# A change to a kernel

A Trainium2 kernel in raw Bass. Each change is traced through the code before it is run; then its result is given, and at the end why.

## The inputs

From the reference program:

~~~python
kernel_name = 'mk_vit_tower_postln_d1_tok_img1024_r4_8a078d'
~~~

The reference program's inputs, by name, type and shape:

~~~text
x: float32 [16, 3, 96, 96]
L0_tok_W: float32 [768, 256]
L0_attn_ln1_g: float32 [256]
L0_attn_ln1_b: float32 [256]
L0_attn_Wqkv: float32 [256, 768]
L0_attn_bqkv: float32 [768]
L0_attn_Wo: float32 [256, 256]
L0_attn_bo: float32 [256]
L0_attn_ln2_g: float32 [256]
L0_attn_ln2_b: float32 [256]
L0_attn_W1: float32 [256, 1024]
L0_attn_b1: float32 [1024]
L0_attn_W2: float32 [1024, 256]
L0_attn_b2: float32 [256]
L0_ffn_W1: float32 [8, 256, 1024]
L0_ffn_b1: float32 [8, 1024]
L0_ffn_W2: float32 [8, 1024, 256]
L0_ffn_b2: float32 [8, 256]
L0_ffn_Wr: float32 [256, 8]
L0_ffn_br: float32 [8]
~~~

## The kernel

This version passes the check below. Parts that the changes do not touch are left out, as marked.

~~~python
from contextlib import ExitStack
import numpy as np
import concourse.bass as bass
from concourse.bass import ds
from concourse import mybir
ALU = mybir.AluOpType
ACT = mybir.ActivationFunctionType
F32 = mybir.dt.float32
BF16 = mybir.dt.bfloat16
FP16 = mybir.dt.float16
I32 = mybir.dt.int32
AX = mybir.AxisListType.X
P = 128
IMGS, SEQ, D, H, HD = 16, 36, 256, 16, 16
TOK = IMGS * SEQ
KT = D // P
TILES = [(t, min(P, TOK - t)) for t in range(0, TOK, P)]
NT = len(TILES)
PATCH_K = 3 * 16 * 16 // P
F = 1024
FT = F // P
E = 8
PAIRS = IMGS // 2
EARLY_IMGS = 2 * P // SEQ // 2 * 2
HG = 2
HP = H // HG
PW = 2 * SEQ
VW = HG * HD
PARTS = ((0, 2 * P), (2 * P, TOK))
LATE = NT - 2
SL = 32
HALF = 64
PER = 2
LW = 96
CAP = PER * SL
KEPT = 2
GP = P // SL
FG = F // GP
FIXED = E * PER
SPARE = max(k + (TOK - k * CAP - k) // SL for k in range(1, E + 1) if TOK >= k * (CAP + 1))
RF = FIXED // GP
RD = -(-SPARE // GP)
NR = RF + RD
FIRST = 0
ASKED = [r for r in range(1, RF)] + [FIRST] + [r for r in range(RF, NR)]
BW = F + D
FAR = 4096.0
EXP_W = KT * F + FT * D
ROW_W = D + 2
EPS = 1e-5
ROUND = 2.0 ** 23
NEG = -1e30
def const_layout():
    at, out = 0, {}
    for name, w in (("ident", P), ("headmask", 4), ("cos", NT * HD), ("sin", NT * HD), ("before", P), ("ones", P),
                    ("vmask", D), ("causal", 8 * SEQ), ("id64", 64), ("tokno", NT),
                    ("earlier", (E + 1) * E), ("spareno", GP * RD * E), ("slotno", P), ("eidx", E), ("home", E),
                    ("away", E), ("owner", FIXED), ("part", 1)):
        out[name] = (at, at + w)
        at += w
    return out, at
def shape_constants():
# ... lines 63 to 65 left out
    def put(name, a):
        lo, hi = lay[name]
        c[:, lo:hi] = np.broadcast_to(a, (P,) + a.shape[1:]).reshape(P, hi - lo)
    put("ident", np.eye(P))
    put("headmask", ((p[:, None] % 64) // HD == np.arange(4)[None, :]).astype(np.float32))
    inv = 1.0 / 10000.0 ** (np.arange(0, HD, 2, dtype=np.float32) / np.float32(HD))
# ... lines 72 to 82 left out
    put("causal", np.tile(ca, (1, 8)))
# ... lines 84 to 96 left out
def tower(nc, xT_d, tokw_d, wqkv_d, wo_d, w1_d, w2_d, we_d, wr_d, rows_d, cols_d, eb_d, const_d, out_d):
    ctx = ExitStack()
    with ctx:
        def sb(name, shape, dt=F32):
            return ctx.enter_context(nc.sbuf_tensor(name, shape, dt))
        def sem(name):
            return ctx.enter_context(nc.semaphore(name))
        lay, cw = const_layout()
        const = sb("const", [P, cw])
        def cst(name):
            return const[:, lay[name][0]:lay[name][1]]
        ident = cst("ident")
        tok_dram = nc.dram_tensor("token_rows", [TOK + 1, ROW_W], F32, kind="Internal").ap()
        v_dram = nc.dram_tensor("v_scratch", [TOK, D], F32, kind="Internal").ap()
        RES = 2
# ... lines 112 to 114 left out
        def carve(n):
            at[0] += n
            assert at[0] <= (E - RES) * EXP_W
            return early[:, at[0] - n:at[0]]
# ... lines 119 to 139 left out
        pay = sb("pay", [P, NT, ROW_W])
        x2 = carve(NT * D).rearrange("p (i c) -> p i c", i=NT)
        nT = sb("nT", [P, KT, TOK])
        oT = nT
# ... lines 144 to 146 left out
        scr = sb("scr", [P, 6336 + 576 + 16])
        nrm = [x2, pay, pay]
        qk = scr[:, 0:1024].rearrange("p (b n) -> p b n", b=2)
        ropec = scr[:, 1024:2048].rearrange("p (b n) -> p b n", b=2)
# ... lines 151 to 153 left out
        QTW = TOK + 32
# ... lines 155 to 162 left out
        AW = NT * P // 2
# ... lines 164 to 198 left out
        score = [ctx.enter_context(nc.psum_tensor(f"bank{b}{b + 1}", [P, 1024], F32)) for b in (0, 2)]
        bank = [score[b // 2][:, (b % 2) * 512:(b % 2 + 1) * 512] for b in range(4)]
        bank45 = ctx.enter_context(nc.psum_tensor("bank45", [P, 1024], F32))
        bank += [bank45[:, 0:512], bank45[:, 512:1024]]
        bank67 = ctx.enter_context(nc.psum_tensor("bank67", [P, 1024], F32))
# ... lines 204 to 236 left out
        pT_mm = sem("pT_mm")
        pT_ready = sem("pT_ready")
        av_mm = sem("av_mm")
        oT_ready = sem("oT_ready")
        mid_ready = sem("mid_ready")
        wo_mm = sem("wo_mm")
# ... lines 243 to 286 left out
            def square_times(out):
                if y.shape[1] == 1:
                    link(eng.scalar_tensor_tensor(out=out, in0=y, scalar=y, in1=vh, op0=ALU.mult, op1=ALU.mult))
                else:
                    link(eng.tensor_tensor(a, y, y, ALU.mult))
                    link(eng.tensor_tensor(out, a, vh, ALU.mult))
# ... lines 293 to 300 left out
        def rounds_in_use(eng):
            eng.wait_ge(meta_ready, 2)
            return eng.value_load(metai[0:1, GP * RD:GP * RD + 1], min_val=RF, max_val=NR)
        def w1_of(e, g, k):
            at = e * EXP_W + (g * KT + k) * FG
            return we[:, at:at + FG]
        def w2_of(e, j):
            at = e * EXP_W + KT * F + j * D
            return we[:, at:at + D]
        flat = "p k n -> p (k n)"
        def spare_w2_of(i, j):
            at = spare_w2_at(i) + j * D
            return we[:, at:at + D]
# ... lines 314 to 316 left out
        def spare_w1_of(i, g, k):
            at = (g * KT + k) * FG
            for home in spare_homes[i]:
                if at < home.shape[-1]:
                    return home[:, at:at + FG]
                at -= home.shape[-1]
        def spare_w2_at(i):
            return i * EXP_W + (KT * F if i < 2 * GP - 2 else 0)
        def told_bank(q):
            return 4 if q == 1 else 5 if q < RF else 7
        def place(r, s):
            return s // PER + GP // PER * r if r < RF else (r - RF) % 2 * GP + s
        @block.sync
        def _(sp):
            for k in range(PATCH_K):
                sp.dma_start(xT[:, k, :], xT_d[:, k, :]).then_inc(xt_in[k], 16)
                sp.dma_start(tokw[:, k, :], tokw_d[:, k, :]).then_inc(xt_in[k], 16)
            sp.dma_start(const[:, :], const_d).then_inc(const_in, 16)
            sp.dma_start(cols[:, :], cols_d).then_inc(const_in, 16)
            sp.dma_start(rows[:, :], rows_d.broadcast_to((P, 5 * D + NT * E))).then_inc(rows_in, 16)
            sp.dma_start(wqkv[:, :, :], wqkv_d).then_inc(wqkv_in, 16)
            sp.dma_start(wo[:, :, :], wo_d).then_inc(mlp_in, 16)
            sp.dma_start(w1[:, :, :], w1_d).then_inc(mlp_in, 16)
            sp.dma_start(w2[:, :, :], w2_d).then_inc(mlp_in, 16)
            sp.dma_start(wr[:, :, 0:E], wr_d).then_inc(mlp_in, 16)
            sp.wait_ge(blank_ready, 1)
            sp.dma_start(tok_dram[0:1, :], blank[:, :]).then_inc(rows_out, 16)
            for i, (t0, n) in enumerate(TILES):
                sp.wait_ge(vt_ready, i + 1)
                sp.dma_start(v_dram[t0:t0 + n, :], vt[0:n, i, :]).then_inc(vt_out[i], 16)
                if i in (2, NT - 1):
                    part = 0 if i == 2 else 1
                    lo, hi = (0, EARLY_IMGS) if part == 0 else (EARLY_IMGS, IMGS)
                    for t in range(2) if part == 0 else range(2, NT):
                        sp.wait_ge(vt_out[t], 16)
                    for j in range(HG):
                        sp.dma_start(vrep[SEQ * j:SEQ * (j + 1), lo:hi, :],
                                     v_dram.rearrange("(i k) c -> k i c", k=SEQ)[:, lo:hi, :])\
                            .then_inc(vrep_in[part], 16)
            sp.wait_ge(bias_clear, 1)
            for q in (0, 2, 3):
                sp.dma_start(bias[q * SL:q * SL + E, :], eb_d).then_inc(bias_in, 16)
            sp.wait_ge(av_mm, PAIRS)
            for e in range(E - 1):
                sp.dma_start(we[:, e * EXP_W:(e + 1) * EXP_W], we_d[e]).then_inc(we_in[e], 16)
            sp.wait_ge(up_mm, 2 * FT)
            sp.wait_ge(hx_ready, NT)
            for e in range(E - 1, E):
                sp.dma_start(we[:, e * EXP_W:(e + 1) * EXP_W], we_d[e]).then_inc(we_in[e], 16)
            whole = TOK // P
            sp.wait_ge(pay_ready, 2)
            sp.dma_start(tok_dram[1:1 + whole * P, :].rearrange("(i p) c -> p i c", p=P), pay[:, 0:whole, :])\
                .then_inc(rows_out, 16)
            sp.dma_start(tok_dram[1 + whole * P:, :], pay[0:TOK - whole * P, whole, :]).then_inc(rows_out, 16)
            def owner(k):
                return sp.value_load(metai[0:1, k:k + 1], min_val=0, max_val=E - 1)
            def spare_up(k, e):
                i, lo = k % (2 * GP), 0
                for dst in spare_homes[i]:
                    n = dst.shape[-1]
                    sp.dma_start(dst, we_d[ds(e, 1), :, lo:lo + n].rearrange("o p c -> (o p) c"))\
                        .then_inc(spare_w1[i], 16)
                    lo += n
            def spare_down(k, e):
                at = spare_w2_at(k % (2 * GP))
                sp.dma_start(we[:, at:at + FT * D], we_d[ds(e, 1), :, KT * F:EXP_W].rearrange("o p c -> (o p) c"))\
                    .then_inc(spare_w2[k % (2 * GP)], 16)
            sp.wait_ge(meta_ready, 1)
            o = [owner(k) for k in range(4)]
            for k in range(KEPT):
                sp.wait_ge(spare_w1[k], 16 * len(spare_homes[k]))
            sp.wait_ge(up_slot[PER - 1], 1)
            spare_up(2, o[2])
            sp.wait_ge(up_slot[GP - 1], 1)
            spare_up(3, o[3])
            o += [owner(k) for k in (4, 5)]
            sp.wait_ge(up_slot[PER - 1], 2)
            spare_up(4, o[4])
            sp.wait_ge(up_slot[GP - 1], 2)
            spare_up(5, o[5])
            o += [owner(k) for k in (6, 7)]
            sp.wait_ge(round_mm, 1)
            spare_down(0, o[0])
            spare_down(1, o[1])
            sp.wait_ge(up_slot[PER - 1], 3)
            spare_up(6, o[6])
            sp.wait_ge(up_slot[GP - 1], 3)
            spare_up(7, o[7])
            sp.wait_ge(round_mm, 2)
            spare_down(2, o[2])
            spare_down(3, o[3])
            sp.wait_ge(up_slot[PER - 1], 4)
            spare_down(6, o[6])
            sp.wait_ge(up_slot[GP - 1], 4)
            spare_down(7, o[7])
            sp.wait_ge(round_mm, 3)
            spare_down(4, o[4])
            spare_down(5, o[5])
            n_rounds = rounds_in_use(sp)
            for r in range(RF + 2, NR):
                with sp.If(n_rounds > r):
                    for k in range(GP * (r - RF), GP * (r - RF + 1)):
                        e = owner(k)
                        if k % GP == 0:
                            sp.wait_ge(up_slot[GP - 1], r - 1)
                        spare_up(k, e)
                        if k % GP == 0:
                            sp.wait_ge(round_mm, r - 1)
                        spare_down(k, e)
        @block.tensor
        def _(pe):
            def transpose_tile(l, i):
                t0, n = TILES[i]
                b = bank[(1 if l == 2 else 5) + i % 2]
                pe.wait_ge(nrm_ready[l], i + 1)
                if i >= 2:
                    pe.wait_ge(nT_ready[l], i - 1)
                for k in range(KT):
                    last = pe.transpose(b[:, k * P:k * P + n], nrm[l][0:n, i, k * P:(k + 1) * P], ident[0:n, 0:n])
                last.then_inc(nT_mm[l], 1)
            def embed(i, k):
                t0, n = TILES[i]
                at = 0 if i < NT - 1 else HALF * (k % 2)
                step = 1 if i < NT - 1 else 2
                last = pe.matmul(bank[i][at:at + n, 0:D], xT[:, k, t0:t0 + n], tokw[:, k, :],
                                 start=(k < step), stop=(k >= PATCH_K - step))
                if k == PATCH_K - 1:
                    last.then_inc(tok_mm, 1)
            assert PATCH_K // 3 == 2
            for k in range(PATCH_K // 3):
                pe.wait_ge(xt_in[k], 32)
                for i in range(NT - 1):
                    embed(i, k)
            for k in range(PATCH_K // 3):
                embed(NT - 1, k)
            for i in range(NT):
                if i == NT - 1:
                    pe.wait_ge(const_in, 32)
                    transpose_tile(0, 0)
                for k in range(PATCH_K // 3, PATCH_K):
                    if i == 0:
                        pe.wait_ge(xt_in[k], 32)
                    embed(i, k)
            def project_qk(i):
                t0, n = TILES[i]
                pe.wait_ge(nT_ready[0], i + 1)
                if i == 0:
                    pe.wait_ge(wqkv_in, 16)
                if i < 2:
                    pe.wait_ge(res_ready, 2 * i + 2)
                if i >= 2:
                    pe.wait_ge(qk_ready, i - 1)
                    pe.wait_ge(vt_ready, i - 1)
                for k in range(KT):
                    last = pe.matmul(bank[2 * (i % 2)][0:n, :], nT[:, k, t0:t0 + n], wqkv[:, k, 0:2 * D],
                                     start=(k == 0), stop=(k == KT - 1))
                last.then_inc(qk_mm, 1)
            def project_v(i):
                t0, n = TILES[i]
                dst = bank[6 if i == NT - 1 else 2 * (i % 2) + 1]
                for k in range(KT):
                    last = pe.matmul(dst[0:n, 0:D], nT[:, k, t0:t0 + n], wqkv[:, k, 2 * D:3 * D],
                                     start=(k == 0), stop=(k == KT - 1))
                last.then_inc(v_mm, 1)
            def turn_qk(i):
                t0, n = TILES[i]
                pe.wait_ge(rope_ready, i + 1)
                if i == 0:
                    pe.wait_ge(res_ready, NT)
                else:
                    pe.wait_ge(qT_ready, i)
                    pe.wait_ge(km_ready, i)
                for j, dst in enumerate((bank[4][:, 0:P], bank[4][:, P:2 * P], bank[7][:, 0:P], bank[4][:, 2 * P:3 * P])):
                    last = pe.transpose(dst[:, 0:n], ropec[0:n, i % 2, j * P:(j + 1) * P], ident[0:n, 0:n])
                last.then_inc(qkT_mm, 1)
            transpose_tile(0, 1)
            for i in range(NT):
                project_qk(i)
                if i < NT - 1:
                    project_v(i)
                if i + 2 < NT:
                    transpose_tile(0, i + 2)
                if i >= 2:
                    turn_qk(i - 2)
            def scores(p):
                tiles = -(-min((2 * p + 1) * SEQ + 64, TOK) // P)
                pe.wait_ge(qT_ready, tiles)
                pe.wait_ge(km_ready, tiles)
                if p == 0:
                    pe.wait_ge(mask_ready, 2)
                    pe.wait_ge(qk_ready, NT)
                    pe.wait_ge(vt_ready, NT - 1)
                if p == PAIRS - 1:
                    pe.wait_ge(qpad_ready, 1)
                if p >= 2:
                    pe.wait_ge(dif_ready, p - 1)
                for half in range(2):
                    r = slice(64 * half, 64 * half + 64)
                    for im in range(2):
                        pe.matmul(bank[2 * (p % 2) + half][64 * im:64 * im + 64, 0:8 * SEQ], id64[r, :], caus[r, :],
                                  start=True, stop=False, skip_group_check=True)
                for t in range(KT):
                    for half in range(2):
                        r = slice(64 * half, 64 * half + 64)
                        for im in range(2):
                            q0 = (2 * p + im) * SEQ
                            last = pe.matmul(bank[2 * (p % 2) + half][64 * im:64 * im + 64,
                                                                      t * 4 * SEQ:(t + 1) * 4 * SEQ],
                                             qT[r, t, q0:q0 + 64], km[r, t, :, q0:q0 + SEQ],
                                             start=False, stop=True, skip_group_check=True)
                last.then_inc(score_mm, 1)
            def turn_probs(p):
                pe.wait_ge(prob_ready, p + 1)
                if p >= 1:
                    pe.wait_ge(pT_ready, p)
                else:
                    pe.wait_ge(nT_ready[0], NT)
                    pe.wait_ge(qT_ready, NT)
                    pe.wait_ge(km_ready, NT)
                for g in range(HP):
                    last = pe.transpose(bank45[0:HG * SEQ, g * P:(g + 1) * P],
                                        prob[:, p % 2, g * HG * SEQ:(g + 1) * HG * SEQ], ident)
                last.then_inc(pT_mm, 1)
            def values(p):
                b = bank[6 + p % 2]
                pe.wait_ge(pT_ready, p + 1)
                pe.wait_ge(vb_ready, p + 1)
                if p == 0:
                    pe.wait_ge(vt_ready, NT)
                if p >= 2:
                    pe.wait_ge(oT_ready, p - 1)
                same = cst("vmask")[0:HG * SEQ, 0:VW]
                for t in range(KT):
                    for im in range(2):
                        for g in range(4):
                            pe.matmul(b[g * VW:(g + 1) * VW, t * PW + im * SEQ:t * PW + (im + 1) * SEQ],
                                      vb[0:HG * SEQ, 2 * p + im, 4 * t + g, :],
                                      pT[0:HG * SEQ, p % 2, 4 * t + g, im * SEQ:(im + 1) * SEQ],
                                      start=True, stop=True)
                    for g in range(4):
                        last = pe.matmul(b[g * VW:(g + 1) * VW, (KT + t) * PW:(KT + t + 1) * PW], same,
                                         pT[0:HG * SEQ, p % 2, 4 * t + g, :], start=True, stop=True)
                last.then_inc(av_mm, 1)
            def out_proj(i):
                t0, n = TILES[i]
                if i == 0:
                    pe.wait_ge(mlp_in, 64)
                    pe.wait_ge(dif_ready, PAIRS)
                if i == 3:
                    pe.wait_ge(pT_ready, PAIRS)
                pe.wait_ge(oT_ready, -(-(t0 + n) // (2 * SEQ)))
                for k in range(KT):
                    last = pe.matmul(bank[i][0:n, 0:D], oT[:, k, t0:t0 + n], wo[:, k, :],
                                     start=(k == 0), stop=(k == KT - 1))
                last.then_inc(wo_mm, 1)
            project_v(NT - 1)
            turn_qk(NT - 2)
            scores(0)
            scores(1)
            turn_qk(NT - 1)
            scores(2)
            turn_probs(0)
            for p in range(2, PAIRS):
                if p >= 3:
                    scores(p)
                turn_probs(p - 1)
                values(p - 2)
            values(PAIRS - 2)
            turn_probs(PAIRS - 1)
            out_proj(0)
            values(PAIRS - 1)
            for i in range(1, NT):
                out_proj(i)
            pe.wait_ge(oT_ready, PAIRS)
            transpose_tile(1, 0)
            transpose_tile(1, 1)
            for s, (h0, h1) in enumerate(PARTS):
                pe.wait_ge(nT_ready[1], -(-h1 // P))
                for j in range(FT):
                    q = s * FT + j
                    if q < 4:
                        pe.wait_ge(x2_ready, q + 1)
                    if FT - 1 - LATE <= q < FT - 1:
                        transpose_tile(1, NT - FT + 1 + q)
                    if q >= 4:
                        pe.wait_ge(hid_ready, q - 3)
                    for k in range(KT):
                        last = pe.matmul(bank[q % 4][:, 0:h1 - h0], w1[:, k, j * P:(j + 1) * P],
                                         nT[:, k, h0:h1], start=(k == 0), stop=(k == KT - 1))
                    last.then_inc(up_mm, 1)
            for i, (t0, n) in enumerate(TILES):
                pe.wait_ge(hid_ready, FT if t0 + n <= PARTS[0][1] else 2 * FT)
                if i == 0:
                    pe.wait_ge(x2_ready, NT)
                if i == 1:
                    pe.wait_ge(nT_ready[1], NT)
                if i == NT - 1:
                    pe.wait_ge(rows_in, 16)
                    pe.wait_ge(wide_ready, 1)
                    pe.matmul(bank[3][:, 0:NT * LW].rearrange("p (i e) -> p i e", e=LW)[:, :, 0:E], cst("ones")[0:1, :],
                              rows[0:1, 5 * D:].rearrange("p (i e) -> p i e", e=E),
                              start=True, stop=False, skip_group_check=True)
                for j in range(FT):
                    at = 0 if i < NT - 1 else HALF * (j % 2)
                    step = 1 if i < NT - 1 else 2
                    last = pe.matmul(bank[(4 + i) % 8][at:at + n, 0:D], hidT[:, j, t0:t0 + n], w2[:, j, :],
                                     start=(j < step), stop=(j >= FT - step))
                last.then_inc(down_mm, 1)
            def logits(i):
                t0, n = TILES[i]
                pe.wait_ge(nT_ready[2], i + 1)
                for k in range(KT):
                    last = pe.matmul(bank[3][0:n, i * LW:(i + 1) * LW], nT[:, k, t0:t0 + n], wr[:, k, :],
                                     start=False, stop=(k == KT - 1), skip_group_check=True)
                return last
            def keep_busy(n):
                for _ in range(n):
                    pe.matmul(bank[7][:, 0:2 * P], ident, const[:, 0:2 * P], start=True, stop=True)
            transpose_tile(2, 0)
            for i in range(1, NT):
                if i == NT - 1:
                    logits(i - 1)
                    keep_busy(1)
                transpose_tile(2, i)
                if i < NT - 1:
                    logits(i - 1)
            last = logits(NT - 1)
            last.then_inc(logit_mm, 1)
            def up_bias(r, lo=0, hi=GP):
                for s in range(lo, hi):
                    if r:
                        pe.wait_ge(eh_ready[s], r)
                    for g in range(GP):
                        pe.matmul(bank[s][g * SL:(g + 1) * SL, 0:FG], mine[:, r * P + s * SL:r * P + (s + 1) * SL],
                                  biasb[:, g * FG:(g + 1) * FG], start=True, stop=False)
            pe.wait_ge(mine_ready, 1)
            pe.wait_ge(bias_split, 3)
            up_bias(0, 0, GP - 1)
            keep_busy(1)
            pe.wait_ge(onehot_ready, 1)
            pe.wait_ge(bf_ready, 3)
            pe.matmul(bank[4][:, 0:(NT + 1) * E], beforeb[:, :], onehotb[:, :, :].rearrange("p i e -> p (i e)"),
                      start=True, stop=False, skip_group_check=True)
            for j in range(NT):
                later = NT - j
                last = pe.matmul(bank[4][:, (j + 1) * E:(NT + 1) * E].rearrange("p (i e) -> p i e", e=E), onesb[:, :],
                                 onehotb[:, j:j + 1, :].broadcast_to((P, later, E)),
                                 start=False, stop=(j == NT - 1), skip_group_check=True)
            last.then_inc(rank_mm, 1)
            keep_busy(3)
            def number(q):
                pe.wait_ge(permb_ready, q + 1)
                dst = bank[told_bank(q)][:, 2 * P + q:2 * P + q + 1]
                for i, (t0, n) in enumerate(TILES):
                    last = pe.matmul(dst, permb[q % len(permb)][0:n, i, :], tokb[0:n, i:i + 1],
                                     start=(i == 0), stop=(i == NT - 1))
                last.then_inc(tid_mm, 1)
            def gather():
                for k in range(KT):
                    for i, (t0, n) in enumerate(TILES):
                        if k == 0 and i in (0, 2):
                            pe.wait_ge(perm_ready, 1 if i == 0 else 2)
                        last = pe.matmul(bank[6 + k][:, 0:P], pay[0:n, i, k * P:(k + 1) * P],
                                         perm[0:n, i, :], start=(i == 0), stop=(i == NT - 1))
                    last.then_inc(gather_mm, 1)
                    if k == 0:
                        number(0)
                number(1)
            def turn(r):
                pe.wait_ge(xr_in[r], 16)
                if r > 1:
                    pe.wait_ge(turn_ready, r - 1)
                for k in range(KT):
                    last = pe.transpose(bank[6][:, k * P:(k + 1) * P], xr[:, r, k * P:(k + 1) * P], ident)
                last.then_inc(turn_mm, 1)
            def up(r):
                for s in range(GP):
                    e = place(r, s)
                    if r < RF:
                        pe.wait_ge(we_in[e], 16)
                    else:
                        pe.wait_ge(spare_w1[e], 16 * len(spare_homes[e]) * ((r - RF) // 2 + 1))
                    for k in range(KT):
                        for g in range(GP):
                            last = pe.matmul(bank[s][g * SL:(g + 1) * SL, 0:FG],
                                             xeT[:, r % 2, k, s * SL:(s + 1) * SL],
                                             w1_of(e, g, k) if r < RF else spare_w1_of(e, g, k),
                                             start=False, stop=(k == KT - 1))
                    last.then_inc(up_slot[s], 1)
            def down(r):
                y = bank[4 + r % 2]
                if r >= 2:
                    pe.wait_ge(y_read, r - 1)
                for s in range(GP):
                    pe.matmul(y[s * SL:(s + 1) * SL, 0:D], mine[:, r * P + s * SL:r * P + (s + 1) * SL],
                              biasb[:, F:BW], start=True, stop=False)
                for j in range(FT):
                    for s in range(GP):
                        if j == 0:
                            if r >= RF:
                                pe.wait_ge(spare_w2[place(r, s)], 16 * ((r - RF) // 2 + 1))
                            pe.wait_ge(ehT_ready[s], r + 1)
                        last = pe.matmul(y[s * SL:(s + 1) * SL, 0:D], ehT[:, r % 2, s, j * SL:(j + 1) * SL],
                                         w2_of(place(r, s), j) if r < RF else spare_w2_of(place(r, s), j),
                                         start=False, stop=(j == FT - 1))
                last.then_inc(round_mm, 1)
            pe.wait_ge(shift_ready, 1)
            gather()
# ... lines 725 to 765 left out
        def _(v):
            count = [0]
            def link(ins):
                count[0] += 1
                ins.then_inc(dve, 1)
                v.wait_ge(dve, count[0])
            def mark(ins):
                count[0] += 1
                ins.then_inc(dve, 1)
            seen = [0]
            def stats(src, i):
                n = TILES[i][1]
                seen[0] += 1
                link(v.bn_stats(bst[0:n, i, :], src[0:n, i, :]))
                v.bn_aggr(mv[0:n, i, :], bst[0:n, i, :]).then_inc(stat_ready, 1)
            def normalise(l, src, lo, hi):
                v.wait_ge(stat_ready, seen[0])
                vh, y, a, b = (nw[:, j, lo:hi] for j in range(4))
                inverse_root(v, link, vh, y, a, b, mv[:, lo:hi, 1])
                for i in range(lo, hi):
                    n = TILES[i][1]
                    v.tensor_scalar(nrm[l][0:n, i, 0:D], src[0:n, i, :], mv[0:n, i, 0:1], nw[0:n, 1, i:i + 1],
                                    ALU.subtract, ALU.mult).then_inc(nrm_ready[l], 1)
            def empty_qk(i):
                n = TILES[i][1]
                v.wait_ge(qk_mm, i + 1)
                if i == 0:
                    v.wait_ge(rows_in, 16)
                if i >= 2:
                    v.wait_ge(ropec_ready, i - 1)
                v.tensor_tensor(qk[0:n, i % 2, :], bank[2 * (i % 2)][0:n, :], rows[0:n, 0:2 * D],
                                ALU.add).then_inc(qk_ready, 1)
            def empty_v(i):
                n = TILES[i][1]
                src = bank[6 if i == NT - 1 else 2 * (i % 2) + 1]
                v.wait_ge(v_mm, i + 1)
                v.tensor_tensor(vt[0:n, i, :], src[0:n, 0:D], rows[0:n, 2 * D:3 * D],
                                ALU.add).then_inc(vt_ready, 1)
            def rotate(i):
                n = TILES[i][1]
                v.wait_ge(qk_ready, i + 1)
                if i >= 2:
                    v.wait_ge(rope_ready, i - 1)
                q4 = qk[0:n, i % 2, :].rearrange("p (h a c) -> p h a c", a=2, c=HD // 2)
                s4 = ropes[0:n, i % 2, :].rearrange("p (h a c) -> p h a c", a=2, c=HD // 2)
                sn = cst("sin")[0:n, i * HD:(i + 1) * HD].rearrange("p (o a c) -> p o a c", o=1, a=2)
                for a in range(2):
                    last = v.tensor_tensor(s4[:, :, a, :], q4[:, :, 1 - a, :],
                                           sn[:, :, a, :].broadcast_to((n, 2 * H, HD // 2)), ALU.mult)
                last.then_inc(ropes_ready, 1)
            def mask_keys(i):
                t0, n = TILES[i]
                v.wait_ge(qkT_mm, i + 1)
                src = bank[7][:, 0:n].rearrange("p (o n) -> p o n", o=1).broadcast_to((P, 4, n))
                hm = cst("headmask").rearrange("p (h o) -> p h o", o=1).broadcast_to((P, 4, n))
                v.tensor_tensor(km[:, 0, :, t0:t0 + n], src, hm, ALU.mult).then_inc(km_ready, 1)
            link(v.memset(mv[:, :, :], 1.0))
            link(v.memset(onehotb[:, :, :], 0.0))
            for lo, hi in ((0, 1), (1, 3), (3, NT)):
                for i in range(lo, hi):
                    if i == NT - 1:
                        n = TILES[i][1]
                        v.wait_ge(half_ready, 1)
                        v.tensor_tensor(res[0:n, i, :], bank[i][0:n, 0:D], res[0:n, i, :], ALU.add).then_inc(res_ready, 1)
                    v.wait_ge(res_ready, i + 1)
                    stats(res, i)
                normalise(0, res, lo, hi)
            v.wait_ge(const_in, 32)
            for i in range(NT):
                empty_qk(i)
                if i < NT - 1:
                    empty_v(i)
                rotate(i)
                if i >= 2:
                    mask_keys(i - 2)
            empty_v(NT - 1)
            mask_keys(NT - 2)
            def soft_in(p):
                v.wait_ge(score_mm, p + 1)
                if p >= 2:
                    v.wait_ge(prob_ready, p - 1)
                s4 = score[p % 2][:, :].rearrange("p (b n) -> p b n", b=2)[:, :, 0:8 * SEQ]\
                    .rearrange("p b (h k) -> p b h k", k=SEQ)
                link(v.tensor_reduce(mx[:, p % 2, :].rearrange("p (b h) -> p b h", b=2), s4, AX, ALU.max))
                v.tensor_tensor(dif[:, p % 2, :].rearrange("p (b h k) -> p b h k", b=2, k=SEQ), s4,
                                mx[:, p % 2, :].rearrange("p (b h o) -> p b h o", b=2, o=1)
                                .broadcast_to((P, 2, 8, SEQ)), ALU.subtract).then_inc(dif_ready, 1)
            def soft_out(p):
                v.wait_ge(av_mm, p + 1)
                b = bank[6 + p % 2]
                link(v.reciprocal(rinv[:, p % 2, :], b[:, KT * PW:2 * KT * PW]))
                v.tensor_tensor(oT[:, :, p * PW:(p + 1) * PW], b[:, 0:KT * PW].rearrange("p (t n) -> p t n", t=KT),
                                rinv[:, p % 2, :].rearrange("p (t n) -> p t n", t=KT), ALU.mult).then_inc(oT_ready, 1)
            def add_x2(i):
                n = TILES[i][1]
                v.wait_ge(wo_mm, i + 1)
                v.wait_ge(mid_ready, i + 1)
                v.tensor_tensor(x2[0:n, i, :], bank[i][0:n, 0:D], mid[0:n, i, :], ALU.add).then_inc(x2_ready, 1)
                v.wait_ge(x2_ready, i + 1)
                stats(x2, i)
            soft_in(0)
            mask_keys(NT - 1)
            for p in range(1, PAIRS + 2):
                if p < PAIRS:
                    soft_in(p)
                if p == PAIRS + 1:
                    add_x2(0)
                if p >= 2:
                    soft_out(p - 2)
            add_x2(1)
            normalise(1, x2, 0, 2)
            for i in range(2, NT):
                add_x2(i)
            normalise(1, x2, 2, NT)
            v.wait_ge(bias_in, 16 * 3)
            link(v.tensor_copy(biasb[:, :], bias[:, :]))
            for lo in (2 * SL, 3 * SL):
                link(v.tensor_tensor(bias[lo:, :], bias[lo:, :], biasb[lo:, :], ALU.subtract))
                link(v.tensor_copy(biasb[lo:, :], bias[lo:, :]))
            v.sem_inc(bias_split, 3)
            for lo, hi in ((0, 2), *((i, i + 1) for i in range(2, NT))):
                for i in range(lo, hi):
                    n = TILES[i][1]
                    v.wait_ge(down_mm, i + 1)
                    v.wait_ge(hx_ready, i + 1)
                    link(v.tensor_tensor(mid[0:n, i, :], bank[(4 + i) % 8][0:n, 0:D], res[0:n, i, :], ALU.add))
                    if i == NT - 1:
                        link(v.tensor_tensor(mid[0:n, i, :], bank[(4 + i) % 8][HALF:HALF + n, 0:D], mid[0:n, i, :], ALU.add))
                    stats(mid, i)
                normalise(2, mid, lo, hi)
            lgb = [P, NT, E]
            v.tensor_copy(pay[:, :, D + 1], cst("tokno")).then_inc(pay_ready, 1)
            v.wait_ge(logit_mm, 1)
            full = NT - 1
            last_n = TILES[full][1]
            lgp = bank[3][:, 0:NT * LW].rearrange("p (i e) -> p i e", e=LW)[:, :, 0:E]
            link(v.tensor_reduce(lmax[:, :], lgp, AX, ALU.max))
            top = lmax[:, :].rearrange("p (i o) -> p i o", o=1).broadcast_to(lgb)
            link(v.tensor_tensor(first[:, :, :], lgp, top, ALU.is_equal))
            v.tensor_tensor(lg[:, :, :], lgp, top, ALU.subtract).then_inc(shift_ready, 1)
            eidx = cst("eidx").rearrange("p (o e) -> p o e", o=1).broadcast_to(lgb)
            link(v.scalar_tensor_tensor(out=first[:, :, :], in0=first[:, :, :], scalar=-float(E), in1=eidx,
                                        op0=ALU.mult, op1=ALU.add))
            link(v.tensor_reduce(row[:, :], first[:, :, :], AX, ALU.min))
            chosen = row[:, :].rearrange("p (i o) -> p i o", o=1).broadcast_to(lgb)
            v.tensor_tensor(onehotb[:, 0:full, :], first[:, 0:full, :], chosen[:, 0:full, :], ALU.is_equal)
            v.tensor_tensor(onehotb[0:last_n, full, :], first[0:last_n, full, :], chosen[0:last_n, full, :],
                            ALU.is_equal).then_inc(onehot_ready, 1)
            link(v.tensor_tensor(onehot[:, :, :], first[:, :, :], chosen, ALU.is_equal))
            v.wait_ge(expl_ready, 1)
            link(v.tensor_reduce(gate[:, :], lg[:, :, :], AX, ALU.add))
            v.reciprocal(pay[:, :, D], gate[:, :]).then_inc(pay_ready, 1)
            link(v.tensor_scalar(seat[:, :], row[:, :], float(CAP), float(CAP * E), ALU.mult, ALU.add))
            v.wait_ge(rank_mm, 1)
            ranks = bank[4][:, 0:NT * E].rearrange("p (i e) -> p i e", e=E)
            mark(v.tensor_scalar(cnt[:, 0, :], bank[4][:, NT * E:(NT + 1) * E], (SL - 1) / 2 - CAP, 1.0 / SL, ALU.add, ALU.mult))
            link(v.tensor_tensor(first[:, :, :], ranks, onehot[:, :, :], ALU.mult))
            mark(v.tensor_scalar(cnt[:, 1, :], cnt[:, 0, :], 0.0, ROUND, ALU.max, ALU.add))
            link(v.tensor_reduce(row[:, :], first[:, :, :], AX, ALU.add))
            t9 = tmp[:, 0:(E + 1) * E].rearrange("p (a b) -> p a b", b=E)
            mark(v.scalar_tensor_tensor(out=t9, in0=cnt[:, 1, :].rearrange("p (o e) -> p o e", o=1).broadcast_to((P, E + 1, E)),
                                        scalar=-ROUND, in1=cst("earlier").rearrange("p (a b) -> p a b", b=E),
                                        op0=ALU.add, op1=ALU.mult))
            mark(v.tensor_scalar(over[:, :], row[:, :], float(CAP), FAR, ALU.is_ge, ALU.mult))
            link(v.tensor_tensor(seat[:, :], row[:, :], seat[:, :], ALU.add))
            mark(v.tensor_reduce(runs[:, :], t9, AX, ALU.add))
            link(v.tensor_tensor(row[:, :], seat[:, :], over[:, :], ALU.add))
            def place_rows(lo, hi):
                v.tensor_tensor(perm[:, lo:hi, :],
                                row[:, lo:hi].rearrange("p (i o) -> p i o", o=1).broadcast_to((P, hi - lo, P)),
                                cst("slotno").rearrange("p (o n) -> p o n", o=1).broadcast_to((P, hi - lo, P)),
                                ALU.is_equal).then_inc(perm_ready, 1)
            def ask(q, where):
                if q >= len(permb):
                    v.wait_ge(tid_mm, q - len(permb) + 1)
                v.scalar_tensor_tensor(out=permb[q % len(permb)],
                                       in0=where[:, :].rearrange("p (i o) -> p i o", o=1).broadcast_to((P, NT, P)),
                                       scalar=float(-P * ASKED[q]),
                                       in1=cst("slotno").rearrange("p (o n) -> p o n", o=1).broadcast_to((P, NT, P)),
                                       op0=ALU.add, op1=ALU.is_equal).then_inc(permb_ready, 1)
            def told(lo, hi):
                v.wait_ge(tid_mm, hi)
                v.tensor_copy(tidi[:, lo:hi], bank[told_bank(lo)][:, 2 * P + lo:2 * P + hi]).then_inc(tid_ready, 1)
            tc = tmp[:, :].rearrange("p (c e) -> p c e", e=E)
            mark(v.tensor_tensor(tc, begins.rearrange("p (o e) -> p o e", o=1).broadcast_to((P, GP * RD, E)),
                                 cst("spareno").rearrange("p (c e) -> p c e", e=E), ALU.is_le))
            place_rows(0, 2)
            v.wait_ge(dve, count[0])
            mark(v.tensor_reduce(meta[:, :], tc, AX, ALU.add))
            place_rows(2, NT)
            v.wait_ge(dve, count[0])
            v.tensor_copy(metai[:, 0:GP * RD], meta[:, :]).then_inc(meta_ready, 1)
            mark(v.tensor_scalar(more[:, 0:1], runs[:, E:], (GP - 1) / 2, 1.0 / GP, ALU.add, ALU.mult))
            ask(0, row)
            v.wait_ge(dve, count[0])
            mark(v.tensor_scalar(more[:, 0:1], more[:, 0:1], RF + ROUND, None, ALU.add))
            ask(1, row)
            v.wait_ge(dve, count[0])
            v.tensor_scalar(metai[:, GP * RD:GP * RD + 1], more[:, 0:1], -ROUND, None, ALU.add).then_inc(meta_ready, 1)
            told(0, 1)
            told(1, 2)
# ... lines 967 to 983 left out
            def turn_hidden(r):
                for s in range(GP):
                    v.wait_ge(eh_ready[s], r + 1)
                    if r >= 2:
                        v.wait_ge(round_mm, r - 1)
                    v.transpose(ehT[:, r % 2, s, :], eh[:, s, :]).then_inc(ehT_ready[s], 1)
            closed = [0]
            def close(ins):
                closed[0] += 1
                ins.then_inc(fin, 1)
                v.wait_ge(fin, closed[0])
# ... lines 995 to 1031 left out
        def _(a):
            def keep_tokens(i):
                n = TILES[i][1]
                a.wait_ge(tok_mm, i + 1)
                if i < NT - 1:
                    a.activation(res[0:n, i, :], bank[i][0:n, 0:D], ACT.Copy).then_inc(res_ready, 1)
                else:
                    a.activation(res[0:n, i, :], bank[i][HALF:HALF + n, 0:D], ACT.Copy).then_inc(half_ready, 1)
            def affine_T(l, i, g, b):
                t0, n = TILES[i]
                a.wait_ge(nT_mm[l], i + 1)
                for k in range(KT):
                    last = a.activation(nT[:, k, t0:t0 + n], bank[5 + i % 2][:, k * P:k * P + n], ACT.Identity,
                                        scale=cols[:, g * KT + k:g * KT + k + 1],
                                        bias=cols[:, b * KT + k:b * KT + k + 1])
                last.then_inc(nT_ready[l], 1)
            def copy_qT(i):
                t0, n = TILES[i]
                a.wait_ge(qkT_mm, i + 1)
                for h in range(4):
                    a.activation(km[:, 1, h, t0:t0 + n], bank[4][:, 2 * P:2 * P + n], ACT.Copy,
                                 scale=cst("headmask")[:, h:h + 1])
                a.activation(qT[:, :, t0:t0 + n], bank[4][:, 0:2 * P].rearrange("p (t n) -> p t n", t=KT)[:, :, 0:n],
                             ACT.Copy).then_inc(qT_ready, 1)
# ... lines 1056 to 1068 left out
            def exps(p):
                a.wait_ge(dif_ready, p + 1)
                if p >= 2:
                    a.wait_ge(pT_mm, p - 1)
                a.activation(prob[:, p % 2, :], dif[:, p % 2, :], ACT.Exp, scale=float(HD) ** -0.5)\
                    .then_inc(prob_ready, 1)
            def copy_pT(p):
                a.wait_ge(pT_mm, p + 1)
                if p >= 2:
                    a.wait_ge(av_mm, p - 1)
                a.activation(pT[0:HG * SEQ, p % 2, :, :].rearrange("p g (i n) -> p (g i) n", i=2),
                             bank45[0:HG * SEQ, :].rearrange("p (g n) -> p g n", n=64)[:, :, 0:SEQ],
                             ACT.Copy).then_inc(pT_ready, 1)
            for p in range(PAIRS + 1):
                if p >= 2:
                    copy_pT(p - 1)
                if p < PAIRS:
                    exps(p)
                if p == 1:
# ... lines 1088 to 1106 left out
            def hidden(r):
                for s in range(GP):
                    a.wait_ge(up_slot[s], r + 1)
                    if r:
                        a.wait_ge(ehT_ready[s], r)
                    a.activation(eh[:, s, :], bank[s][:, 0:FG], ACT.Gelu).then_inc(eh_ready[s], 1)
            def keep_turned(r):
                a.wait_ge(turn_mm, r)
                a.activation(xeT[:, r % 2, :, :].rearrange("p k n -> p (k n)"), bank[6][:, 0:KT * P], ACT.Copy)\
                    .then_inc(turn_ready, 1)
            def keep_spare_up(k, e):
                lo = 0
                for dst in spare_homes[k]:
                    n = dst.shape[-1]
                    a.activation(dst, we[:, ds(e * EXP_W + lo, n)], ACT.Copy).then_inc(spare_w1[k], 16)
                    lo += n
            def keep_gathered(k):
                a.wait_ge(gather_mm, k + 1)
                a.activation(xeT[:, 0, k, :], bank[6 + k][:, 0:P], ACT.Copy).then_inc(gather_ready, 1)
# ... lines 1126 to 1128 left out
            def owner(k):
                return a.value_load(metai[0:1, k:k + 1], min_val=0, max_val=E - 1)
# ... lines 1131 to 1144 left out
        def _(g):
# ... lines 1146 to 1148 left out
            g.tensor_copy(beforeb[:, :], cst("before")).then_inc(bf_ready, 1)
# ... lines 1150 to 1155 left out
            def link(ins):
                count[0] += 1
                ins.then_inc(pl, 1)
                g.wait_ge(pl, count[0])
# ... lines 1160 to 1171 left out
            R = HG * SEQ
            vm = cst("vmask")[0:R, :].rearrange("p (i c) -> p i c", i=1).broadcast_to((R, 2, D))
            for p in range(PAIRS):
                if p == 0:
                    g.wait_ge(vrep_in[0], 16 * HG)
# ... lines 1177 to 1191 left out
            for i, (t0, n) in enumerate(TILES):
                link(g.tensor_tensor(res[0:n, i, :], res[0:n, i, :], x2[0:n, i, :], ALU.add))
                g.tensor_tensor(res[0:n, i, :], res[0:n, i, :], rows[0:n, 4 * D:5 * D], ALU.add).then_inc(hx_ready, 1)
            def fetch(q, told):
                r = ASKED[q]
                g.wait_ge(tid_ready, told)
                g.indirect_dma_start(xr[:, r, :], None, tok_dram, bass.IndirectOffsetOnAxis(tidi[:, q:q + 1], 0))\
                    .then_inc(xr_in[r], 16)
# ... lines 1200 to 1208 left out
            def store(r):
                o = r % 3
                g.wait_ge(eout_ready, 2 * r + 2)
                g.indirect_dma_start(out_d, bass.IndirectOffsetOnAxis(eti[:, o:o + 1], 0), eout[o], None,
                                     bounds_check=TOK - 1, oob_is_err=False).then_inc(out_st[o], 16)
# ... lines 1214 to 1221 left out
def kernel(x, L0_tok_W, L0_attn_ln1_g, L0_attn_ln1_b, L0_attn_Wqkv, L0_attn_bqkv, L0_attn_Wo, L0_attn_bo,
# ... lines 1223 to 1226 left out
    def on_partitions(w):
        w = np.asarray(w)
        return w.reshape(-1, P, w.shape[-1]).transpose(1, 0, 2)
# ... lines 1230 to 1236 left out
    rows = np.concatenate([np.asarray(L0_attn_bqkv)[qkv_cols], np.asarray(L0_attn_bo), np.asarray(L0_attn_b2),
                           np.tile(np.asarray(L0_ffn_br), NT)])[None, :]
# ... lines 1239 to 1251 left out
    args = [nc.dram_tensor(k + "_in", a.shape, F32, kind="ExternalInput").ap() for k, a in arrays.items()]
    out = nc.dram_tensor("out", (TOK, D), F32, kind="ExternalOutput").ap()
# ... lines 1254 to 1257 left out
~~~

## The check

Each version is built for the chip and then run in the instruction-level simulator with its race detector on. The run must end, and the outputs must be finite and agree with the reference within bounds. A version can fail by a data race, a semaphore race, a deadlock, NaN or inf, wrong values, a read of memory that it has not written, or a refusal by the build. The simulator fills memory that was never written with NaN and refuses most reads of bytes that still belong to an earlier tile. The race detector takes semaphore waits and drains, with what follows from them, as order. Queue order serves between TensorE's matmuls and transposes, except in the row-tile case below; on another engine it does not order a compute instruction's write after an earlier compute instruction's read, whatever the distance. It also counts as data races, when nothing orders them, two engines on one PSUM bank and 32-partition quadrant, reads included; two matmuls from different row tiles of one tiling mode into one bank and quadrant; and two Pool instructions in which different Q7 cores both read or both write the same 16 partitions, the cores being counted from each operand's start partition. A wait on an engine's compute instruction covers its earlier compute instructions. Most reads of SBUF or PSUM bytes last written under another tensor's name are refused, padding included.

## Change 1, to the kernel above

~~~diff
--- before.py
+++ after.py
@@ -425,6 +425,9 @@
                         spare_down(k, e)
         @block.tensor
         def _(pe):
+            def keep_busy(n, b=7):
+                for _ in range(n):
+                    pe.matmul(bank[b][:, 0:2 * P], ident, const[:, 0:2 * P], start=True, stop=True)
             def transpose_tile(l, i):
                 t0, n = TILES[i]
                 b = bank[(1 if l == 2 else 5) + i % 2]
@@ -584,16 +587,22 @@
             values(PAIRS - 2)
             turn_probs(PAIRS - 1)
             out_proj(0)
+            out_proj(1)
             values(PAIRS - 1)
-            for i in range(1, NT):
-                out_proj(i)
-            pe.wait_ge(oT_ready, PAIRS)
+            out_proj(2)
+            pe.wait_ge(oT_ready, PAIRS - 1)
+            pe.wait_ge(pT_ready, PAIRS)
+            keep_busy(3, 5)
             transpose_tile(1, 0)
             transpose_tile(1, 1)
+            keep_busy(1, 4)
             for s, (h0, h1) in enumerate(PARTS):
                 pe.wait_ge(nT_ready[1], -(-h1 // P))
                 for j in range(FT):
                     q = s * FT + j
+                    if q == 1:
+                        out_proj(NT - 2)
+                        out_proj(NT - 1)
                     if q < 4:
                         pe.wait_ge(x2_ready, q + 1)
                     if FT - 1 - LATE <= q < FT - 1:
@@ -629,9 +638,6 @@
                     last = pe.matmul(bank[3][0:n, i * LW:(i + 1) * LW], nT[:, k, t0:t0 + n], wr[:, k, :],
                                      start=False, stop=(k == KT - 1), skip_group_check=True)
                 return last
-            def keep_busy(n):
-                for _ in range(n):
-                    pe.matmul(bank[7][:, 0:2 * P], ident, const[:, 0:2 * P], start=True, stop=True)
             transpose_tile(2, 0)
             for i in range(1, NT):
                 if i == NT - 1:
@@ -870,10 +876,10 @@
                     soft_in(p)
                 if p == PAIRS + 1:
                     add_x2(0)
+                    add_x2(1)
+                    normalise(1, x2, 0, 2)
                 if p >= 2:
                     soft_out(p - 2)
-            add_x2(1)
-            normalise(1, x2, 0, 2)
             for i in range(2, NT):
                 add_x2(i)
             normalise(1, x2, 2, NT)
~~~

### Trace

1. The diff, hunk by hunk.
- `keep_busy` moves to the head of the tensor block and gains `b=7`. It writes `bank[b][:, 0:256]` from `ident` and `const`.
- After `out_proj(0)`, the order becomes `out_proj(1)`, `values(7)`, `out_proj(2)`, waits `oT_ready` 7 and `pT_ready` 8, `keep_busy(3, 5)`, two transposes, `keep_busy(1, 4)`. The wait for `oT_ready` 8 before the transposes goes.
- `out_proj(3)` and `out_proj(4)` move into the MLP loop at `q == 1`, touching banks 3 and 4 and `wo_mm`.
- The old `keep_busy` definition is removed.
- On the Vector engine, `add_x2(1)` and `normalise(1, x2, 0, 2)` move ahead of `soft_out(7)`.

2. Constants: TOK = 576, NT = 5 (four tiles of 128, one of 64), PAIRS = 8, FT = 8, LATE = 3, PW = 72, PARTS (0,256) and (256,576). `out_proj(i)` waits `oT_ready` at ceil((t0+n)/72): 2, 4, 6, 8, 8 for i = 0..4.

3. `keep_busy` definition. The later calls `keep_busy(1)` and `keep_busy(3)` take b = 7 as before. Its operands lie in `const`, loaded under `pe.wait_ge(const_in, 32)` before `transpose_tile(0, 0)`. Contraction is 128 rows and the output 256 fp32 columns, half a bank, which is legal.

4. `out_proj(1)` before `values(7)`. Does bank 1 still hold scores being read? `out_proj(0)` waits `dif_ready` 8, which follows every subtraction that reads banks 0-3, and the subtraction follows its linked max. The same wait covers banks 2 and 3. `wo` is covered by `mlp_in` 64. Its columns of `oT`, 128:256, come from pairs 1 to 3, and `oT_ready` 4 covers them.

5. Can this stretch deadlock? `values(7)` waits `pT_ready` 8, `vb_ready` 8 and `oT_ready` 6. The Vector engine makes `soft_out(5)` at p = 7 and `soft_out(6)` at p = 8, the latter needing `av_mm` 7 from `values(6)`, issued before `out_proj(0)`. At p = 9 the Vector engine does `add_x2(0)` and `add_x2(1)`, needing `wo_mm` 1 and 2, both issued before `values(7)`. They do not need the tensor queue to reach any later point. `soft_out(7)` then needs `av_mm` 8, which `values(7)` gives without waiting for anything from p = 9. `mid_ready` 2 is raised on unprinted lines; the print shows no dependence of it on pair 7, and its producer is untouched.

6. Wait reduced from `oT_ready` 8 to 7. What did 8 protect? `transpose_tile(1, 0)` writes bank 5 and `transpose_tile(1, 1)` writes bank 6. Bank 6 was last written by `values(6)` and read by `soft_out(6)`, whose final read increments `oT_ready` to 7, and the reciprocal before it is linked. Bank 7 belongs to `values(7)` and `soft_out(7)`; neither transpose touches it. The reduced count is exact for the banks used.

7. Bank 7's next writer: the down loop with i = 3, bank (4+3)%8 = 7. By then `out_proj(3)` has waited `oT_ready` 8 on the same engine, so the read by `soft_out(7)` is over.

8. `keep_busy(3, 5)` and `keep_busy(1, 4)`. The last reader of `bank45` in either half is `copy_pT(7)` on the Scalar engine. `pe.wait_ge(pT_ready, PAIRS)` now stands explicitly before the first of them; formerly it came only inside `out_proj(3)`. Each write has start=True, so it clears bits in a bank with no group open. Earlier writers there, the `turn_probs` transposes with the full 128 rows among them, all take operands that start at partition 0, so no differing row tile arises. The following `transpose_tile(1, 0)` into bank 5 is on the same engine, also with 128 rows, and queue order serves.

9. Does `keep_busy(1, 4)` meet another engine? At that time the Scalar engine may read banks 5 and 6 in `affine_T(1, 0)` and `affine_T(1, 1)`, and the Vector engine bank 7 or 2. Bank 4 is a separate bank from all of these, and `add_x2(4)` reads it only after `wo_mm` 5. `out_proj(4)` overwrites it later on the same engine with start=True at k = 0. No collision.

10. `oT = nT` is the aliasing risk. `affine_T(1, 0)` writes columns 0:128 and `affine_T(1, 1)` 128:256, each after `nT_mm[1]`. Does a pending `out_proj` read those columns? `out_proj(0)` and `out_proj(1)` precede the transposes in the queue, and the wait on a transpose covers them. `out_proj(2)` reads 256:384, also earlier. `out_proj(3)` reads 384:512 and `out_proj(4)` 512:576; these are next rewritten by `affine_T(1, 3)` and `affine_T(1, 4)`, after transposes issued at q = 5 and 6 (tile index q - 2). Those come after q = 1. `soft_out(7)` writes columns 504:576, disjoint from the early affine writes and from the MLP reads 0:256 of s = 0. It is also ordered before `affine_T(1, 4)` through `oT_ready` 8 and the tensor queue.

11. MLP loop by hand.
- q = 0: `nT_ready[1]` 2 and `x2_ready` 1, write bank 0. `add_x2(0)` read bank 0 before that increment.
- q = 1: `out_proj(3)` waits `oT_ready` 8 and writes bank 3; `out_proj(4)` writes bank 4; then `x2_ready` 2 and bank 1.
- q = 2 and 3: `x2_ready` 3 and 4, banks 2 and 3.
- q = 4: `transpose_tile(1, 2)` waits `nrm_ready[1]` 3, which needs `add_x2(4)` and so `wo_mm` 5, already issued at q = 1.
No cycle appears. `nT_ready[1]` 2 needs `normalise(1, x2, 0, 2)`, now before `soft_out(7)` and dependent on `wo_mm` 2 and `mid_ready` 2. `wo_mm` still rises in tile order.

12. Vector-side move. `normalise` waits `stat_ready` at `seen[0]`, counted in trace order, so the count stays exact; `dve` links likewise. It writes `nw[:, :, 0:2]` and `pay[.., 0:2, ..]`; earlier normalisation reads of `nw` and `mv` are ordered through `nrm_ready[0]`, the tensor engine and `wo_mm`. `soft_out(7)` writes `rinv[:, 1, :]`, last read by `soft_out(5)`; `values(7)` waited `oT_ready` 6 and `av_mm` 8 carries that back. `inverse_root` is only partly printed and unaltered.

13. Expert loads start at `av_mm` 8. Work formerly before `values(7)` has not been pushed past it: `out_proj(1)` moved the other way, and the later out projections already followed it. They still precede `up_mm` 16, which guards expert 7. `x2` is a separate `carve` range, so earlier writing of tile 1 falls on no other carved buffer; its old use as `nrm[0]` ended before `wo_mm`.

14. Down loop: bank 4 waits `x2_ready` 5, bank 5 waits `nT_ready[1]` 5, and bank 6 is covered by the same. Both waits still stand.

15. Weighing: no fault was found. The riskiest new access is `transpose_tile(1, 1)` into bank 6 with `soft_out(7)` still to run, closed by `pe.wait_ge(oT_ready, PAIRS - 1)`. Next is the filler in banks 4 and 5, closed by `pe.wait_ge(pT_ready, PAIRS)`. The forecast is a pass, with some doubt left to unprinted Scalar and Pool lines.

Verdict before the run: it passes the check (chance of passing: 88 in 100).

### Result

The version passed the check. It also gave the right result on a Trainium2 chip.

## Why change 1 passed

A near version failed with a data race:

~~~text
PsumBankConflict: PSUM bank conflict (core 0): PE WRITE(bank67) and the earlier DVE READ(bank67) both use PSUM bank 7, partitions 0-31, and nothing orders them: the earlier instruction is DVE instruction #116 and engine PE is only synchronized with DVE instructions through #115.
Prior Instruction I-2365 : DVE Reciprocal wait:S[av_mm]>=8 out=[dt.float32@rinv_set+144:[[288, 128], [1, 144]]] in=[dt.float32@bank67_set+656:[[1024, 128], [1, 144]]]  update:S[dve]++1
[cut]
~~~

From that version to this one:

~~~diff
--- before.py
+++ after.py
@@ -596,5 +596,5 @@
             transpose_tile(1, 0)
             transpose_tile(1, 1)
-            keep_busy(1, 7)
+            keep_busy(1, 4)
             for s, (h0, h1) in enumerate(PARTS):
                 pe.wait_ge(nT_ready[1], -(-h1 // P))
~~~

The reduced wait was the most exposed place. `pe.wait_ge(oT_ready, PAIRS - 1)` proves that `soft_out` has finished pairs 0 to 6 only. Pair 7 sits in `bank[6 + p % 2]`, bank 7, and may still be read. Until `out_proj(NT - 2)` waits for `oT_ready` 8 at `q == 1`, the tensor engine must therefore leave bank 7 alone.

The passing version does: `transpose_tile(1, 0)` and `transpose_tile(1, 1)` write banks 5 and 6, and `keep_busy(1, 4)` writes bank 4. Pair 6's reads of bank 6 end before `oT_ready` 7. Bank 4's last reader, `copy_pT(7)`, is closed by `pe.wait_ge(pT_ready, PAIRS)`.

The near version had `keep_busy(1, 7)` there instead. The message names its pair: a PE write to bank 7 against the `Reciprocal` waiting `av_mm>=8`, which is `soft_out(7)`. It reads at offset 656 = 512 + 144, bank 7 from column `KT * PW`. The tensor engine was synchronised through DVE instruction #115, and the reciprocal is #116.

The deciding rule is in the message and in the Trainium skill's PSUM page: two engines on one bank and quadrant need an order, reads included. The simulator and the chip run both passed.

The trace in hindsight. Steps 6, 8 and 9 decided it: the count of 7 fits banks 5 and 6, and bank 4 is free of other engines. Step 8 is false in "formerly it came only inside `out_proj(3)`": `values(7)` also waits `pT_ready` 8, by `pe.wait_ge(pT_ready, p + 1)`, as step 5 says, and it preceded the transposes before the change too. The explicit wait is thus repeated cover.

Steps 5 (`mid_ready` producer), 12 (`inverse_root`) and 13 (the memory behind `carve`) rested partly on left-out lines. The pass settles those doubts for the simulator; the chip's right result agrees.

To carry over. When a semaphore wait ahead of filler matmuls is lowered by one, list which PSUM bank the unfinished item still occupies, and check that every tensor write before the full count avoids that bank.
